# A change to a kernel

A Trainium2 kernel in raw Bass. Each change is traced through the code before it is run; then its result is given, and at the end why.

## The inputs

From the reference program:

~~~python
kernel_name = 'mk_recurrent_d2_jaxref_r8_777ed4'
~~~

The reference program's inputs, by name, type and shape:

~~~text
L0_attn_hidden_states: float32 [8, 512, 128]
L0_attn_W_qkv: float32 [2048, 128]
L0_attn_conv_w: float32 [2048, 1, 4]
L0_attn_W_z: float32 [1024, 128]
L0_attn_W_b: float32 [16, 128]
L0_attn_W_a: float32 [16, 128]
L0_attn_dt_bias: float32 [16]
L0_attn_A_log: float32 [16]
L0_attn_norm_weight: float32 [64]
L0_attn_W_out: float32 [128, 1024]
L0_ffn_ln_g: float32 [128]
L0_ffn_ln_b: float32 [128]
L0_ffn_router_w: float32 [128, 8]
L0_ffn_up_W: float32 [8, 128, 512]
L0_ffn_up_b: float32 [8, 512]
L0_ffn_down_W: float32 [8, 512, 128]
L0_ffn_down_b: float32 [8, 128]
L0_ffn_spec0_W: float32 [2, 512, 512]
L0_ffn_spec0_b: float32 [2, 512]
L0_ffn_ln0_g: float32 [2, 512]
L0_ffn_ln0_b: float32 [2, 512]
L0_ffn_spec1a_W: float32 [2, 512, 256]
L0_ffn_spec1a_b: float32 [2, 256]
L0_ffn_spec1b_W: float32 [2, 256, 512]
L0_ffn_spec1b_b: float32 [2, 512]
L0_ffn_ln1_g: float32 [2, 512]
L0_ffn_ln1_b: float32 [2, 512]
L0_ffn_spec2_W: float32 [2, 512, 512]
L0_ffn_spec2_b: float32 [2, 512]
L1_attn_ln1_w: float32 [128]
L1_attn_ln1_b: float32 [128]
L1_attn_ln2_w: float32 [128]
L1_attn_ln2_b: float32 [128]
L1_attn_q_w: float32 [128, 128]
L1_attn_q_b: float32 [128]
L1_attn_k_w: float32 [128, 128]
L1_attn_k_b: float32 [128]
L1_attn_v_w: float32 [128, 128]
L1_attn_v_b: float32 [128]
L1_attn_o_w: float32 [128, 128]
L1_attn_o_b: float32 [128]
L1_attn_in_proj_w: float32 [128, 512]
L1_attn_conv_w: float32 [256, 4]
L1_attn_conv_b: float32 [256]
L1_attn_x_proj_w: float32 [256, 40]
L1_attn_dt_w: float32 [8, 256]
L1_attn_dt_b: float32 [256]
L1_attn_A_log: float32 [256, 16]
L1_attn_D_param: float32 [256]
L1_attn_ssm_out_w: float32 [256, 128]
L1_attn_mix_weight: float32 [128]
L1_attn_ffn_w1: float32 [128, 512]
L1_attn_ffn_b1: float32 [512]
L1_attn_ffn_w2: float32 [512, 128]
L1_attn_ffn_b2: float32 [128]
L1_ffn_centroids: float32 [8, 128]
L1_ffn_ln_g: float32 [128]
L1_ffn_ln_b: float32 [128]
L1_ffn_w1: float32 [8, 128, 512]
L1_ffn_b1: float32 [8, 512]
L1_ffn_w2: float32 [8, 512, 128]
L1_ffn_b2: float32 [8, 128]
~~~

## The kernel

This version passes the check below. Parts that the changes do not touch are left out, as marked.

~~~python
from contextlib import ExitStack
import concourse.bass as bass
import numpy as np
from concourse import mybir
F32 = mybir.dt.float32
I32 = mybir.dt.int32
BF16 = mybir.dt.bfloat16
ALU = mybir.AluOpType
ACT = mybir.ActivationFunctionType
AX = mybir.AxisListType
EXP_LN = "natural_log_exp_and_others"
P = 128
H = 128
S = 512
CH = S // P
NB = 8
NT = NB * CH
NVH, NKH, DK = 16, 8, 64
NG = 4
C64 = 64
NCHUNK = S // C64
NM = NB * NCHUNK
# ... lines 23 to 47 left out
    def __init__(self, sem, names, rounds=None):
        self.sem, self.names, self.n, self.first = sem, names, 0, None
# ... lines 50 to 54 left out
    def at(self, rnd, name):
        if self.first is None:
            return self.sem, rnd * len(self.names) + self.names.index(name) + 1
        begin, names = self.first[rnd]
        return self.sem, begin + names.index(name) + 1
# ... lines 60 to 65 left out
        self.sem, self.n = sem, 0
    def up(self):
        self.n += 16
        return self.sem, 16
    def now(self):
        return self.sem, self.n
# ... lines 72 to 91 left out
    for engine in (nc.tensor, nc.scalar, nc.vector, nc.gpsimd, nc.sync):
        for sem, value in signals:
# ... lines 94 to 96 left out
def constants(C):
    nc, pool = C.nc, C.nc.gpsimd
    made = Loads(C.sem("const_made"))
    def wave():
        made.n += 1
        return made.sem
# ... lines 103 to 107 left out
    before = C.w["before"] = C.sb("before", [P, E, E])
# ... lines 109 to 114 left out
    pool.wait_ge(*made.now())
    for name, op, base, mult, step in (("ident", ALU.is_equal, 0, 1, -1), ("mask_strict", ALU.is_ge, -1, -1, 1)):
# ... lines 117 to 120 left out
    pool.wait_ge(*made.now())
    pool.memset(head_ones[0:DK, 0:DK], 1.0).then_inc(wave(), 1)
    pool.wait_ge(*made.now())
    pool.memset(head_ones[DK:P, DK:P], 1.0).then_inc(wave(), 1)
    pool.wait_ge(*made.now())
# ... lines 126 to 131 left out
    pool.wait_ge(*made.now())
    for name, src in (("ident16", ident), ("mask_neg", mask_wide)):
        C.w[name] = C.sb(name, [P, P], BF16)
        pool.tensor_copy(C.w[name][:, :], src[:, :]).then_inc(wave(), 1)
# ... lines 136 to 138 left out
def delta_constants(C, made):
    pool, w = C.nc.gpsimd, C.w
    ident = w["ident"]
    def wave():
        made.n += 1
        return made.sem
# ... lines 145 to 154 left out
    pool.wait_ge(*made.now())
# ... lines 156 to 160 left out
    pool.wait_ge(*made.now())
# ... lines 162 to 168 left out
    pool.wait_ge(*made.now())
    pool.tensor_tensor(id32[:, :], id32[:, :], ident[:, 96:128], ALU.add).then_inc(wave(), 1)
    pool.wait_ge(*made.now())
    for u in range(2):
        for mask, wide in ((mask_o, wide_o), (mask_a, wide_a)):
            pool.tensor_copy(mask[64 * u:64 * u + 64, :], wide[64 * u:64 * u + 64, 64 * u:64 * u + 64]).then_inc(wave(), 1)
        pool.wait_ge(*made.now())
# ... lines 176 to 179 left out
def load_weights(C, ins, loads, names_shapes):
    for name, shape in names_shapes:
        C.w[name] = C.sb(name, shape)
        C.nc.sync.dma_start(C.w[name][tuple(slice(None) for _ in shape)], ins[name]).then_inc(*loads.up())
# ... lines 184 to 193 left out
        self.xn_tok = sb("g_xn_tok", [P, CH, H])
# ... lines 195 to 197 left out
        self.beta, self.eg, self.kf = (sb(f"g_{n}", [NVH, S]) for n in ("beta", "eg", "kf"))
        self.g3 = [sb(f"g_g3{i}", [96, S], BF16) for i in range(2)]
        self.b3 = [sb(f"g_b3{i}", [96, S], BF16) for i in range(2)]
        self.cols = [sb(f"g_cols{i}", [P, NCHUNK, 3, NP]) for i in range(2)]
        self.dram = dram
        self.x_in = [C.loads(f"g_x_in{i}") for i in range(2)]
        self.xn_stored, self.xn_put = C.loads("g_xn_stored"), C.loads("g_xn_put")
# ... lines 205 to 209 left out
        self.pool = C.steps("g_splits", self.POOL)
# ... lines 211 to 234 left out
        self.up = sb("up")
# ... lines 236 to 243 left out
        self.at = C.sb(f"sd_at{i}", [P, NP, C64])
# ... lines 245 to 249 left out
        self.eg = [sb(f"st_eg{i}", [P, NP, C64]) for i in range(3)]
# ... lines 251 to 276 left out
        self.gates, self.half, self.solved, self.chained, self.blocks = -1, -1, [-1, -1], -1, -1
        self.centered, self.routed = False, -1
# ... lines 279 to 282 left out
def solved_through(go, m):
    return go.solved[m % 2] >= m // 2
# ... lines 285 to 289 left out
def project_pe(C, G, X, V, T, go):
# ... lines 291 to 296 left out
        go.free[n] = signal
        return go.banks[n]
    for hf in range(2 * NB):
# ... lines 300 to 303 left out
        if hf % 2 == 0:
# ... lines 305 to 308 left out
            t.then_inc(G.pe.give(b, "tr"), 1)
# ... lines 310 to 320 left out
            pe.wait_ge(*G.act.at(b, "kf"))
            for c in range(NCHUNK):
                tok = slice(c * C64, (c + 1) * C64)
                for u in range(2):
# ... lines 325 to 327 left out
                    t = pe.matmul(cols[half(u), c, 2, :], G.eg[:, c * C64 + C64 - 1:(c + 1) * C64].to_broadcast([NVH, C64]), plus,
                                  start=True, stop=True)
            t.then_inc(G.pe.give(b, "cols"), 1)
            go.gates = b
# ... lines 332 to 346 left out
        go.half = hf
        yield
def project_act(C, G, X, V, T, go):
    act, w = C.nc.scalar, C.w
    for hf in range(2 * NB):
# ... lines 352 to 354 left out
        if hf % 2 == 0:
# ... lines 356 to 358 left out
            act.activation(G.rstd[:, :], G.rstd[:, :], ACT.Exp, scale=-0.5).then_inc(G.act.give(b, "rs"), 1)
            bank = go.banks[go.take()]
            act.wait_ge(*G.pe.at(b, "tr"))
# ... lines 362 to 390 left out
            act.activation(G.eg[:, :], G.g[0:NVH, :], ACT.Exp).then_inc(G.act.give(b, "eg"), 1)
            act.wait_ge(*G.dve.at(b, "kf"))
            act.activation(G.kf[:, :], G.ta[0:NVH, :], ACT.Exp).then_inc(G.act.give(b, "kf"), 1)
# ... lines 394 to 396 left out
            if b >= 2:
                act.wait_ge(*V.dve.at(NCHUNK * (b - 1) - 1, "xp"))
                act.wait_ge(*V.pool.at(NCHUNK * (b - 1) - 2, "scd"))
                for t in T:
                    act.wait_ge(*t.dve.at(NCHUNK * (b - 1) // 2 - 1, "kd"))
            act.activation(G.cols[b % 2][:, :, :, :].rearrange("p c k a -> p (c k a)"), bank[:, 0:NCHUNK * 3 * NP],
                           ACT.Copy).then_inc(G.act.give(b, "cols"), 1)
            go.gates = b
# ... lines 405 to 423 left out
        go.half = hf
        yield
def project_dve(C, G, X, V, T, go):
    dve, w = C.nc.vector, C.w
    for hf in range(2 * NB):
# ... lines 429 to 431 left out
        if hf % 2 == 0:
            x = G.x[b % 2]
            def sig(name):
                return G.dve.give(b, name)
            def was(name):
                return G.dve.at(b, name)
            dve.wait_ge(G.x_in[b % 2].sem, 16 * (b // 2 + 1))
            for c in range(CH):
                dve.bn_stats(G.stats[:, c, :], x[:, c, :]).then_inc(sig(f"s{c}"), 1)
                dve.wait_ge(*was(f"s{c}"))
                dve.bn_aggr(G.mv[:, c, :], G.stats[:, c, :]).then_inc(sig(f"v{c}"), 1)
            dve.wait_ge(*G.act.at(b, "rs"))
# ... lines 444 to 450 stand in the diff
            yield
            go.take()
            go.take()
            yield
            for name, src, t in (("a", G.a, G.ta), ("b", G.b, G.tb)):
                dve.wait_ge(*G.act.at(b, name))
                if name == "a" and b:
                    dve.wait_ge(*G.act.at(b - 1, "kf"))
                dve.scalar_tensor_tensor(out=t[:, :], in0=src[:, :], scalar=-1.0, in1=src[:, :], op0=ALU.mult, op1=ALU.min).then_inc(sig(f"{name}abs"), 1)
# ... lines 460 to 468 left out
            if b:
                dve.wait_ge(*G.act.at(b - 1, "eg"))
# ... lines 471 to 475 left out
            dve.tensor_tensor(G.ta[0:NVH, :].rearrange("p (c t) -> p c t", t=C64), g[:, :, C64 - 1:C64].to_broadcast([NVH, NCHUNK, C64]), g,
                              ALU.subtract).then_inc(sig("kf"), 1)
            dve.wait_ge(*G.act.at(b, "beta"))
            dve.tensor_tensor(G.b[:, :], G.b[:, :], G.g[:, :], ALU.add).then_inc(sig("gb"), 1)
            yield
            go.take()
            go.gates = b
            yield
        cw = w["conv0"]
        for n, block in enumerate(BLOCKS):
            bank = go.banks[go.take()]
            dst = (X.k[i][:, n, :] if n < NG else X.q[i][:, n - NG, :]) if n < 2 * NG else X.v[i][:, n - 2 * NG, :]
# ... lines 488 to 493 left out
            dve.tensor_scalar(dst, bank[:, 3:3 + HALF], cw[:, block, 3:4], None, ALU.mult).then_inc(X.dve.give(hf, f"c{n}3"), 1)
            for j in (2, 1, 0):
                dve.wait_ge(*X.dve.at(hf, f"c{n}{j + 1}"))
                dve.scalar_tensor_tensor(out=dst, in0=bank[:, j:j + HALF], scalar=cw[:, block, j:j + 1], in1=dst,
# ... lines 498 to 504 left out
        go.half = hf
        yield
def project_pool(C, G, X, V, T, go):
# ... lines 508 to 511 left out
    for hf in range(2 * NB):
# ... lines 513 to 515 left out
        if hf % 2 == 0:
# ... lines 517 to 521 left out
            yield
            yield
            def sig(name):
# ... lines 525 to 538 stand in the diff
                    rows = quarter(k)
                    pool.tensor_tensor(src[rows, :], src[rows, :], dst[rows, :], ALU.subtract).then_inc(sig(f"{x}r{k}"), 1)
                for k in (1, 2):
                    rows = quarter(k)
                    pool.wait_ge(*was(f"{x}r{k}"))
                    pool.tensor_copy(dst[rows, :], src[rows, :]).then_inc(sig(f"{x}m{k}"), 1)
                rows = quarter(2)
                pool.wait_ge(*was(x + "m2"))
                pool.tensor_tensor(src[rows, :], src[rows, :], dst[rows, :], ALU.subtract).then_inc(sig(x + "rr"), 1)
# ... lines 548 to 557 stand in the diff
                yield
        go.half = hf
        yield
def project_sp(C, G, X, V, T, go, ins):
    sp = C.nc.sync
    for hf in range(2 * NB):
        b = hf // 2
# ... lines 565 to 575 stand in the diff
            yield
            sp.wait_ge(*G.act.at(b, "eg"))
            sp.dma_start(G.dram[b], G.eg[:, :]).then_inc(*G.stored.up())
# ... lines 579 to 584 stand in the diff
        go.half = hf
        yield
def chunk_of(m):
    b, c = m // NCHUNK, m % NCHUNK
    return b, c, (m // 4) % 2, (c % 4) * C64, c * C64
def solve_pe(C, G, X, D, T, go):
# ... lines 591 to 593 left out
    for r in range(NM // 2):
        m = 2 * r + T.n
        b, c, i, t0, s0 = chunk_of(m)
        while go.half < m // 4 or go.chained < m - 3:
            yield
        g3, b3, k, q_chan, z = G.g3[b % 2], G.b3[b % 2], X.k[i], X.q[i], D[m % 3].z
        def was(engine, name):
            pe.wait_ge(*engine.at(r, name))
        def exponents(bank, mask, rows, name):
            pe.matmul(bank[:, :], w["ident16"][:, :], w[mask][:, :].unsqueeze(1).to_broadcast([P, NP, C64]), start=True, stop=False,
                      skip_group_check=True)
            for p in range(NP):
                pe.matmul(bank[:, p * C64:(p + 1) * C64], w["pick"][:, 2 * p:2 * p + 2, :].rearrange("p u t -> p (u t)"), rows[:, s0:s0 + C64],
                          start=False, stop=False, skip_group_check=True)
            for u in range(2):
                t = pe.matmul(bank[half(u), :], g3[:, s0:s0 + C64], w["minus"][:, u, :, :].rearrange("p a t -> p (a t)"), start=False,
# ... lines 610 to 616 left out
        if m % NCHUNK < 2:
# ... lines 618 to 620 left out
        exponents(bx, "mask_a", b3, "ea")
        if r:
            pe.wait_ge(*T.act.at(r - 1, "low32"))
        exponents(by, "mask_o", g3, "eo")
# ... lines 625 to 628 left out
        for g in range(NG):
            for n, right in enumerate((k, q_chan)):
                for u in range(2):
                    t = pe.matmul(bx[half(u), (n * NG + g) * C64:(n * NG + g + 1) * C64], k[half(u), g, t0:t0 + C64], right[half(u), g, t0:t0 + C64],
# ... lines 633 to 635 left out
        for g in range(NG):
            for u in range(2):
                t = pe.matmul(by[half(u), g * C64:(g + 1) * C64], k[half(u), g, t0:t0 + C64], ident[half(u), half(u)], start=True, stop=True)
# ... lines 639 to 681 left out
        go.solved[T.n] = r
        yield
def solve_act(C, G, X, V, D, T, go):
    act = C.nc.scalar
    bx, by = T.bank
    for r in range(NM // 2):
# ... lines 688 to 690 left out
        def copy(dst, bank, name):
            act.wait_ge(*T.pe.at(r, name))
            act.activation(dst[:, :, :].rearrange("p a t -> p (a t)"), bank[:, :], ACT.Copy).then_inc(T.act.give(r, name), 1)
# ... lines 694 to 699 left out
        act.wait_ge(*T.pe.at(r, "eo"))
# ... lines 701 to 721 left out
        go.solved[T.n] = r
        yield
def solve_dve(C, G, X, V, D, T, go):
    dve = C.nc.vector
    bx, by = T.bank
    for r in range(NM // 2):
        m = 2 * r + T.n
        b, c, i, t0, s0 = chunk_of(m)
# ... lines 730 to 732 left out
        def by_key(a):
            return a[:, :, :].rearrange("p (g j) t -> p g j t", j=2)
# ... lines 735 to 744 left out
        dve.tensor_tensor(by_key(T.up), keys(bx[:, 0:256]), by_key(T.da), ALU.mult).then_inc(T.dve.give(r, "up"), 1)
# ... lines 746 to 748 left out
        dve.tensor_tensor(by_key(d.at), keys(bx[:, 256:512]), by_key(T.do), ALU.mult).then_inc(T.dve.give(r, "at"), 1)
# ... lines 750 to 752 left out
        kf = G.cols[b % 2][:, c, 1, :].rearrange("p (g j) -> p g j", j=2).unsqueeze(3).to_broadcast([P, NG, 2, DK])
        dve.tensor_tensor(by_key(d.kdec), keys(by[:, 0:256]), kf, ALU.mult).then_inc(T.dve.give(r, "kd"), 1)
# ... lines 755 to 771 left out
        go.solved[T.n] = r
        yield
def solve_pool(C, G, X, V, D, T, go):
    pool, w = C.nc.gpsimd, C.w
    for r in range(NM // 2):
# ... lines 777 to 785 left out
        for _ in range(7):
            yield
        go.solved[T.n] = r
        yield
def state_pe(C, G, X, V, D, T, O, go):
    pe, w = C.nc.tensor, C.w
    bp, bq = V.bank
    for m in range(NM):
        b, c, i, t0, s0 = chunk_of(m)
        while not solved_through(go, m):
# ... lines 796 to 805 left out
        for p in range(NP):
            out = slice(p * C64, (p + 1) * C64)
            for u in range(2):
                pe.matmul(bp[half(u), out], v[half(u), p, t0:t0 + C64], w["nid64"][half(u), :], start=True, stop=False, skip_group_check=True)
# ... lines 810 to 824 left out
        if c < NCHUNK - 1:
# ... lines 826 to 837 left out
        go.chained = m
        yield
def state_act(C, V, go):
    act = C.nc.scalar
    for m in range(NM):
        while not solved_through(go, m):
# ... lines 844 to 848 left out
        go.chained = m
        yield
def state_dve(C, G, X, V, O, go):
# ... lines 852 to 856 left out
    for m in range(NM):
        b, c, i, t0, s0 = chunk_of(m)
        while not solved_through(go, m):
# ... lines 860 to 866 left out
        if c < NCHUNK - 1:
# ... lines 868 to 878 left out
        dve.tensor_tensor(V.h[(m // 2) % 3][:, :, (m % 2) * C64:(m % 2 + 1) * C64], pairs(bq), X.sz[i][:, :, t0:t0 + C64],
                          ALU.mult).then_inc(V.dve.give(m, "h"), 1)
        go.chained = m
# ... lines 882 to 893 stand in the diff
        pool.wait_ge(V.eg_in[m % 3].sem, 32 * (m // 3 + 1))
        if m % 4 == 0:
            pool.wait_ge(*X.act.at(m // 4, "q"))
        if m >= 2:
# ... lines 898 to 903 stand in the diff
            else:
                pool.wait_ge(*V.zeroed.at(0, "s"))
            cd = G.cols[b % 2][:, c, 2, :].unsqueeze(2).to_broadcast([P, NP, C64])
            if c < 2:
# ... lines 908 to 913 stand in the diff
def state_sp(C, G, V, go):
    sp = C.nc.sync
    def fetch(m):
        b, c = m // NCHUNK, m % NCHUNK
        if m >= 3:
            sp.wait_ge(*V.pool.at(m - 3, "qd"))
        if c < 2:
            sp.wait_ge(G.stored.sem, 16 * (b + 1))
        for u in range(2):
            sp.dma_start(V.eg[m % 3][half(u), :, :],
                         G.dram[b, u:NVH:2, c * C64:(c + 1) * C64].partition_broadcast(64)).then_inc(*V.eg_in[m % 3].up())
    for m in range(NM):
        while not solved_through(go, m):
# ... lines 927 to 939 stand in the diff
def output_pe(C, V, O, go):
    pe, w = C.nc.tensor, C.w
    def into(signal):
# ... lines 943 to 945 left out
        go.free[n] = signal
        return go.banks[n]
    for n in range(NM // 2):
# ... lines 949 to 957 left out
        bank = into(O.dve.at(n, "s0"))
# ... lines 959 to 962 left out
        go.blocks = n
        yield
def output_act(C, V, O, go):
    act, w = C.nc.scalar, C.w
    for n in range(NM // 2):
# ... lines 968 to 970 left out
        for i in range(2):
# ... lines 972 to 978 left out
            act.activation(rstd, rstd, ACT.Exp, scale=-0.5).then_inc(O.act.give(n, f"rs{i}"), 1)
# ... lines 980 to 982 left out
        go.blocks = n
        yield
def output_dve(C, V, O, Z, go):
    dve = C.nc.vector
    for n in range(NM // 2):
# ... lines 988 to 996 left out
        if n == NT // 2:
            assert go.centered
            dve.wait_ge(*Z.store.now())
        dve.tensor_copy(C.s0[:, n, :], bank[:, 0:P]).then_inc(O.dve.give(n, "s0"), 1)
        go.blocks = n
        yield
def output_pool(C, V, O, go):
    pool = C.nc.gpsimd
    for n in range(NM // 2):
# ... lines 1006 to 1016 left out
        def scale(i):
            h = V.h[n % 3][:, 4 * i:4 * i + 4, :]
            pool.wait_ge(*O.act.at(n, f"rs{i}"))
# ... lines 1020 to 1031 left out
        go.blocks = n
# ... lines 1033 to 1042 left out
class Router:
    PE = ["rt", "rk"]
    ACT = ["ln", "rs"]
    DVE = (["sq", "var", "raw", "lm", "lg", "mx0", "eq0", "wt0", "at0", "on0", "mask", "mx1", "d", "eq1", "wt1", "at1", "on1", "pick"]
           + [f"base{c}" for c in range(CH)] + ["pos", "mine", "slot", "int", "nx"])
    def __init__(self, C, R, G, xn_dram):
# ... lines 1049 to 1054 stand in the diff
        self.rest = sb("rest", [P, CH, E])
        self.pick, self.pos = sb("pick", [P, CH * E]), sb("pos", [P, CH * E])
        self.one_two, self.mine = sb("one_two", [P, 2, CH * E]), sb("mine", [P, 2, CH * E])
# ... lines 1058 to 1062 left out
        def on(buf, at, n, m=1):
            part = buf[:, :, :].rearrange("p c h -> p (c h)")[:, at:at + n * m]
            return part if m == 1 else part.rearrange("p (n m) -> p n m", m=m)
        self.over, self.wide, self.hot = on(G.xn_tok, 0, E, WAYS), on(G.x[0], 0, NTILE, E), on(G.x[1], 0, NTILE, E)
# ... lines 1067 to 1073 left out
def ready_to_route(go, b):
    return go.gates >= b and go.chained >= NCHUNK * b + 1
def router_sp(C, G, M, go):
    sp = C.nc.sync
    for b in range(NB):
        while not ready_to_route(go, b):
# ... lines 1080 to 1086 stand in the diff
def router_pe(C, R, G, M, go):
    pe, w = C.nc.tensor, C.w
    def into(signal):
# ... lines 1090 to 1092 left out
        go.free[n] = signal
        return go.banks[n]
    for b in range(NB):
# ... lines 1096 to 1108 left out
        for _ in range(4):
# ... lines 1110 to 1116 left out
        go.routed = b
        yield
def router_act(C, R, G, M, go):
    act, w = C.nc.scalar, C.w
    for b in range(NB):
# ... lines 1122 to 1127 left out
        act.activation(M.rs[:, :], M.rs[:, :], ACT.Ln, bias=w["eps_ln"][:, 0:1]).then_inc(M.act.give(b, "ln"), 1)
        act.wait_ge(*M.act.at(b, "ln"))
        act.activation(M.rs[:, :], M.rs[:, :], ACT.Exp, scale=-0.5).then_inc(M.act.give(b, "rs"), 1)
        for _ in range(4):
# ... lines 1132 to 1135 left out
        go.routed = b
# ... lines 1137 to 1139 left out
def router_dve(C, R, G, M, go):
    dve, w = C.nc.vector, C.w
    for b in range(NB):
# ... lines 1143 to 1145 left out
        def sig(name):
            return M.dve.give(b, name)
# ... lines 1148 to 1161 left out
        dve.tensor_tensor(M.rs[:, :], G.rstd[:, :], G.rstd[:, :], ALU.mult).then_inc(sig("sq"), 1)
        dve.wait_ge(*was("sq"))
        dve.tensor_tensor(M.rs[:, :], M.rs[:, :], G.mv[:, :, 1], ALU.mult).then_inc(sig("var"), 1)
# ... lines 1165 to 1167 left out
        rs = M.rs[:, :].unsqueeze(2)
        dve.wait_ge(*M.act.at(b, "rs"))
        lg = M.logit[:, :, :].rearrange("p c e -> p (c e)")
        dve.wait_ge(*was("raw"))
        dve.tensor_tensor(M.logit[:, :, :], M.logit[:, :, :], rs.to_broadcast([P, CH, E]), ALU.mult).then_inc(sig("lm"), 1)
# ... lines 1173 to 1197 left out
        for c in range(CH):
# ... lines 1199 to 1201 left out
            elif b:
# ... lines 1203 to 1206 left out
        dve.wait_ge(*was("pos"))
        dve.tensor_tensor(M.mine[:, :, :], M.one_two[:, :, :], M.pos[:, :].unsqueeze(1).to_broadcast([P, 2, CH * E]), ALU.mult).then_inc(sig("mine"), 1)
        dve.wait_ge(*was("mine"))
# ... lines 1210 to 1218 stand in the diff
    dve.wait_ge(*M.last_act.at(0, "ex"))
    dve.tensor_scalar(R.weight[:, 0, :], R.weight[:, 1, :], 1.0, None, ALU.add).then_inc(M.last.give(0, "den"), 1)
    dve.wait_ge(*M.last.at(0, "den"))
# ... lines 1222 to 1225 left out
def router_pool(C, R, G, M, Z, go, routed):
    pool = C.nc.gpsimd
    for b in range(NB):
# ... lines 1229 to 1233 left out
        for _ in range(4):
# ... lines 1235 to 1237 left out
        pool.wait_ge(*M.dve.at(b, "nx"))
        if b == 0:
            pool.wait_ge(Z.cleared.sem, 16 * (E * REGION // 2048))
        for k in range(2):
# ... lines 1242 to 1249 stand in the diff
    dve, w = C.nc.vector, C.w
    plan = R.plan
    def sig(name):
        return plan.give(0, name)
    def after(name):
        dve.wait_ge(*plan.at(0, name))
# ... lines 1256 to 1261 stand in the diff
    dve.wait_ge(*M.start.at(0, "steps"))
    dve.tensor_tensor(M.over[:, :, :], M.count[:, :].unsqueeze(2).to_broadcast([P, E, WAYS]),
                      M.steps256[:, :].unsqueeze(1).to_broadcast([P, E, WAYS]), ALU.is_gt).then_inc(sig("over"), 1)
# ... lines 1265 to 1326 left out
class Centered:
    DVE = [f"{x}{k}" for k in range(4) for x in ("s0", "s1", "s2", "s3", "mean", "w0", "w1", "w2", "w3")]
    def __init__(self, C):
        self.rows = C.s0[:, NT // 2:NT, :].rearrange("p c h -> p (c h)")
# ... lines 1331 to 1336 left out
def tables_act(C, Z, ins, t_mid, t_down, routed, answered):
# ... lines 1338 to 1347 left out
    yield from clear(routed, Z.cleared)
    for e in range(E):
        cols = {0: slice(FB * F, MID_ROW), 1: slice(0, FB * F)}.get(e % 4, slice(0, MID_ROW))
        act.dma_start(t_mid[e * P:(e + 1) * P, cols], ins["t_mid"][e * P:(e + 1) * P, cols]).then_inc(*Z.copied.up())
        yield
        yield
    act.dma_start(t_down[:, 0:SMALL], ins["t_down"]).then_inc(*Z.copied.up())
# ... lines 1355 to 1358 left out
def centered_sp(C, Z, ins, t_mid, t_down, go):
    sp = C.nc.sync
# ... lines 1361 to 1364 left out
    for k in range(4):
        while go.chained < NCHUNK * k + 4:
            yield
        if k == 3:
            sp.wait_ge(*Z.store.now())
            sp.dma_start(Z.small[:, :, :], ins["t_small"]).then_inc(*Z.load.up())
            sp.dma_start(Z.rows, ins["centered_b"].partition_broadcast(P)).then_inc(*Z.load.up())
        else:
            if k:
                sp.wait_ge(*Z.store.now())
            for table, rows in parts(k, ins["t_mid"]):
                sp.dma_start(rows, table).then_inc(*Z.load.up())
# ... lines 1377 to 1382 left out
        sp.wait_ge(*Z.dve.at(0, f"w3{k}"))
        if k == 3:
            sp.dma_start(t_down.rearrange("(e p) n -> p e n", p=P)[:, :, SMALL:DOWN_ROW], Z.small[:, :, :]).then_inc(*Z.store.up())
        else:
            for table, rows in parts(k, t_mid):
                sp.dma_start(table, rows).then_inc(*Z.store.up())
# ... lines 1389 to 1395 left out
        def sig(name):
            return Z.dve.give(0, f"{name}{k}")
# ... lines 1398 to 1411 left out
    go.centered = True
def layer0_delta(C, R, ins, gate_dram, made, t_mid, t_down, routed, answered, xn_dram):
# ... lines 1414 to 1420 left out
    G, X, V, O = Gates(C, gate_dram), Channels(C), State(C, C.bank[4:6]), Output(C)
    T = [Solve(C, n, C.bank[2 * n:2 * n + 2]) for n in range(2)]
    D = [Solved(C, i) for i in range(3)]
# ... lines 1424 to 1426 left out
    M = Router(C, R, G, xn_dram)
    w["router_w"], w["down8"] = C.sb("router_w", [P, E]), C.sb("down8", [P, E])
    for name in ("router_w", "f_ln_g", "f_ln_b"):
        nc.sync.dma_start(w[name][:, :], ins[name]).then_inc(*M.load.up())
# ... lines 1431 to 1433 left out
    nc.scalar.wait_ge(*made.now())
    nc.scalar.activation(w["neg_exp_a"][:, :], w["a_log3"][:, :], ACT.Exp).then_inc(prep.give(0, "exp"), 1)
    nc.vector.wait_ge(*loaded)
    nc.vector.wait_ge(*made.now())
# ... lines 1438 to 1442 left out
    nc.tensor.wait_ge(*made.now())
    nc.tensor.wait_ge(*prep.at(0, "out"))
    nc.gpsimd.wait_ge(*made.now())
    shared = C.bank[6:8]
    go = Emitted(shared)
    in_turn([state_sp(C, G, V, go), solved_marks(T[0], go), solved_marks(T[1], go), project_sp(C, G, X, V, T, go, ins), output_marks(go),
             centered_sp(C, Z, ins, t_mid, t_down, go), router_sp(C, G, M, go)])
    go = Emitted(shared)
    in_turn([state_pool(C, G, X, V, go), *(solve_pool(C, G, X, V, D, t, go) for t in T), project_pool(C, G, X, V, T, go), output_pool(C, V, O, go),
             router_pool(C, R, G, M, Z, go, routed)])
    go = Emitted(shared)
    in_turn([state_pe(C, G, X, V, D, T, O, go), *(solve_pe(C, G, X, D, t, go) for t in T), project_pe(C, G, X, V, T, go), output_pe(C, V, O, go),
             router_pe(C, R, G, M, go)])
    go = Emitted(shared)
    in_turn([state_act(C, V, go), *(solve_act(C, G, X, V, D, t, go) for t in T), project_act(C, G, X, V, T, go), output_act(C, V, O, go),
             tables_act(C, Z, ins, t_mid, t_down, routed, answered), router_act(C, R, G, M, go)])
    go = Emitted(shared)
# ... lines 1460 to 1468 left out
        for _ in range(8):
            yield
        go.solved[T.n] = r
# ... lines 1472 to 1476 left out
        for _ in range(4):
            yield
        go.blocks = n
# ... lines 1480 to 1495 left out
        self.up_in, self.mid_in, self.down_in, self.x_in, self.put = (C.loads(f"e{n}_{name}") for name in ("up_in", "mid_in", "down_in", "x_in", "put"))
        self.tr = C.steps(f"e{n}_transposes", ["tr"])
# ... lines 1498 to 1515 left out
def tiles_pe(C, lines):
    pe, w = C.nc.tensor, C.w
    for k in TURNS:
        for X, i, stage in tiles_of(k, lines):
# ... lines 1520 to 1551 left out
            else:
                if i + 1 < PER_LINE:
                    pe.wait_ge(X.x_in.sem, 32 * (i + 2))
# ... lines 1555 to 1558 left out
                    t.then_inc(X.tr.give(i + 1, "tr"), 1)
# ... lines 1560 to 1566 left out
def tiles_act(C, lines):
    act, w = C.nc.scalar, C.w
    for k in TURNS:
        for X, i, stage in tiles_of(k, lines):
# ... lines 1571 to 1588 left out
            elif stage == 4:
# ... lines 1590 to 1593 left out
                act.activation(X.rstd[:, :], X.rstd[:, :], ACT.Exp, scale=X.small(ROOT)).then_inc(X.act.give(i, "rs"), 1)
# ... lines 1595 to 1598 left out
            elif stage == 5 and i + 1 < PER_LINE:
                act.wait_ge(*X.tr.at(i + 1, "tr"))
                act.activation(X.n_chan[:, :], X.a[:, 0:TILE], ACT.Identity, bias=w["f_ln_b"][:, 0:1],
                               scale=w["f_ln_g"][:, 0:1]).then_inc(X.act.give(i + 1, "nc"), 1)
def tiles_dve(C, lines):
# ... lines 1604 to 1608 left out
    for k in TURNS:
        turn = list(tiles_of(k, lines))
        for X, i, stage in turn:
            if stage == 4:
                dve.wait_ge(*X.act.at(i, "rs"))
# ... lines 1614 to 1623 left out
            elif stage == 5 and i >= 0:
                dve.wait_ge(*X.act.at(i, "g3"))
# ... lines 1626 to 1628 left out
        for X, i, stage in turn:
# ... lines 1630 to 1633 left out
            elif stage == 3:
                for m, made in enumerate(("ba", "bb")):
                    bank = (X.a, X.b)[m]
                    dve.wait_ge(*X.pe.at(i, made))
# ... lines 1638 to 1650 left out
def tiles_pool(C, R, lines, tables, routed, answered):
    pool = C.nc.gpsimd
    t_up, t_mid, t_down = tables
    def at(index):
        return bass.IndirectOffsetOnAxis(ap=index, axis=0)
    def weights(X, i, dst, table, loads):
        t = X.n + NLINE * i
        pool.indirect_dma_start(out=dst[:, :], out_offset=None, in_=table, in_offset=at(R.table_i[:, t:t + 1])).then_inc(*loads.up())
    def rows(X, i):
        t = X.n + NLINE * i
        for c in range(2):
            pool.indirect_dma_start(out=X.x[:, c, :], out_offset=None, in_=routed, in_offset=at(R.source_i[:, t, c:c + 1])).then_inc(*X.x_in.up())
# ... lines 1663 to 1667 left out
    for k in TURNS:
        for X, i, stage in tiles_of(k, lines):
# ... lines 1670 to 1676 left out
            elif stage == 5:
                if i + 2 < PER_LINE:
                    pool.wait_ge(*X.tr.at(i + 1, "tr"))
                    rows(X, i + 2)
                if i >= 0:
                    t = X.n + NLINE * i
                    pool.wait_ge(*X.dve.at(i, "out"))
                    for c in range(2):
                        pool.indirect_dma_start(out=answered, out_offset=at(R.target_i[:, t, c:c + 1]),
                                                in_=X.out[:, c, :], in_offset=None).then_inc(*X.put.up())
# ... lines 1687 to 1706 left out
def between_pool(C, R, Y, answered):
    pool, w = C.nc.gpsimd, C.w
    def gathers(b):
        if b >= 2:
            pool.wait_ge(*Y.dve.at(b - 2, f"b{CH - 1}"))
        for k in range(2):
            for c in range(CH):
                t = b * CH + c
                pool.indirect_dma_start(out=Y.rows[b % 2][:, k * CH + c, :], out_offset=None, in_=answered,
                                        in_offset=bass.IndirectOffsetOnAxis(ap=R.slot[:, k, t:t + 1], axis=0)).then_inc(*Y.got[b % 2].up())
    gathers(0)
    gathers(1)
    for b in range(NB):
# ... lines 1720 to 1726 left out
        pool.tensor_tensor(Y.rstd[b % 2][:, :, :], var[:, :, :], w["minus_half"][:, :].unsqueeze(1).to_broadcast([P, 2, CH]),
                           ALU.pow).then_inc(Y.pool.give(b, "rs"), 1)
        if b + 2 < NB:
            gathers(b + 2)
def between_act(C, L, Y, loaded):
    act, w = C.nc.scalar, C.w
    act.wait_ge(*loaded)
    for b in range(NB + 1):
# ... lines 1735 to 1737 left out
        if b:
            bank = C.bank[6 + (b - 1) % 2]
            act.wait_ge(*Y.pe.at(b - 1, "tr"))
# ... lines 1741 to 1745 left out
def between_pe(C, Y, loaded):
    pe, w = C.nc.tensor, C.w
    pe.wait_ge(*loaded)
    for b in range(NB + 1):
        if b < NB:
# ... lines 1751 to 1755 left out
            t.then_inc(Y.pe.give(b, "tr"), 1)
# ... lines 1757 to 1762 left out
def between_dve(C, R, L, Y):
    dve = C.nc.vector
    for b in range(NB + 2):
# ... lines 1766 to 1780 left out
        if 0 < b <= NB:
            n = (b - 1) % 2
            dve.wait_ge(*Y.pool.at(b - 1, "rs"))
            if b >= 3:
                dve.wait_ge(*Y.pe.at(b - 3, "tr"))
# ... lines 1786 to 1791 left out
        if b < NB:
            stats, mv = Y.stats[b % 2], Y.mv[b % 2]
            dve.wait_ge(*Y.act.at(b, "silu"))
            dve.tensor_tensor(acc, acc, C.s0[:, blocks, :], ALU.mult).then_inc(Y.dve.give(b, "mul"), 1)
# ... lines 1796 to 1807 left out
def layer0_mixture(C, R, L, ins, x_in, tables, routed, answered, xn_dram, x1_dram):
# ... lines 1809 to 1813 left out
    Y = Between(C, X, xn)
# ... lines 1815 to 1842 left out
        self.routed = C.loads("scattered")
        self.spilled, self.x_back = C.loads("x_spilled"), C.loads("x_back")
def layer1_weights(C, ins):
# ... lines 1846 to 1853 left out
    for name in ("v_b", "o_b", "mix", "ffn_b2"):
        w[name] = C.sb(name, [P, H])
        nc.sync.dma_start(w[name][:, :], ins[name].partition_broadcast(P)).then_inc(*loads.up())
# ... lines 1857 to 1947 left out
        for _ in range(go.units):
# ... lines 1949 to 1951 left out
def attention_pe(C, A, Z, T, go):
# ... lines 1953 to 1969 left out
        go.projected = b
        yield
    def end(t, n):
        if n == 1:
# ... lines 1974 to 1976 left out
            last.then_inc(A.end_pe.give(t, "tr"), 1)
# ... lines 1978 to 2059 left out
    go.attended = NB - 1
def attention_act(C, R, A, Z, T, go):
# ... lines 2062 to 2077 left out
        go.projected = b
        yield
    def end(t, n):
        b, i = t // CH, t % CH
        if n == 0:
            act.wait_ge(*A.pe.at(t, f"o{i}"))
            if t:
                act.wait_ge(*A.end_pe.at(t - 1, "tr"))
# ... lines 2086 to 2124 left out
    go.attended = NB - 1
def attention_dve(C, A, Z, T, go):
# ... lines 2127 to 2142 left out
        go.projected = b
        yield
    def end(t, n):
        if n == 1:
            dve.wait_ge(*A.end_pe.at(t, "tr"))
# ... lines 2148 to 2181 left out
    go.attended = NB - 1
# ... lines 2183 to 2194 left out
        go.projected = b
# ... lines 2196 to 2224 left out
    for _ in range(3):
        yield
    go.attended = NB - 1
# ... lines 2228 to 2255 left out
        at = b * DS + n
        i = at % self.N_ROWS
        return self.rows[i], (self.rows_in[i].sem, 16 * (at // self.N_ROWS + 1))
def state_space_sp(C, Z, bc_dram):
    sp = C.nc.sync
    for b in range(NB):
        sp.wait_ge(*Z.prep_act.at(b, "dbc"))
        sp.dma_start(bc_dram[b].rearrange("k n s -> (k n) s"), Z.dbc[DTR:DTR + 2 * DS, :]).then_inc(*Z.stored.up())
        sp.wait_ge(*Z.stored.now())
        for n in range(DS):
            rows, (sem, value) = Z.rows_of(b, n)
            if b * DS + n >= Z.N_ROWS:
                old_b, old_n = (b, n - Z.N_ROWS) if n >= Z.N_ROWS else (b - 1, n - Z.N_ROWS + DS)
                sp.wait_ge(*Z.dve.at(old_b, f"m{old_n}"))
            sp.dma_start(rows[:, :, :], bc_dram[b, :, n, :].partition_broadcast(P)).then_inc(sem, 16)
# ... lines 2271 to 2281 left out
        go.free = Z.prep_act.at(b, left)
# ... lines 2283 to 2297 left out
        go.prepared = b
def prepare_act(C, A, Z, go):
    act, w, bank = C.nc.scalar, C.w, C.bank[7]
    for b in range(NB):
# ... lines 2302 to 2304 left out
        for turn in range(PREP_TURNS):
# ... lines 2306 to 2321 left out
            elif turn in (9, 10):
                m = turn - 9
                act.wait_ge(*Z.prep_pe.at(b, f"dt{m}"))
                if b >= 2:
                    act.wait_ge(*Z.act.at(b - 2, f"a{DS - 1}_{m}"))
# ... lines 2327 to 2333 left out
        go.prepared = b
# ... lines 2335 to 2340 left out
        def sig(name):
            return Z.prep_dve.give(b, name)
# ... lines 2343 to 2367 left out
        go.prepared = b
# ... lines 2369 to 2374 left out
        go.prepared = b
# ... lines 2376 to 2386 left out
        go.fed = b
# ... lines 2388 to 2425 left out
    go.scanned = NB - 1
    yield
def scan_act(C, Z, go):
    act, w, bank = C.nc.scalar, C.w, C.bank[7]
    for b in range(NB):
        while go.prepared < b:
            yield
        def decays(n):
# ... lines 2434 to 2439 left out
            for m in range(DB):
                act.activation(Z.da[n % 2][:, m, m:], Z.dt[b % 2][:, m, m:], ACT.Exp,
                               scale=w["neg_a1"][:, m, n:n + 1]).then_inc(Z.act.give(b, f"a{n}_{m}"), 1)
# ... lines 2443 to 2459 left out
    go.scanned = NB - 1
    yield
def scan_dve(C, Z, T, go):
# ... lines 2463 to 2469 left out
    for b in range(NB):
# ... lines 2471 to 2490 left out
        for n in range(DS):
# ... lines 2492 to 2499 left out
            rows, _ = Z.rows_of(b, n)
# ... lines 2501 to 2506 left out
    go.scanned = NB - 1
# ... lines 2508 to 2524 left out
    go.scanned = NB - 1
# ... lines 2526 to 2555 left out
        go.free = T.dve.at(b, "x2")
# ... lines 2557 to 2564 left out
        go.free = T.act.at(b, "nc")
# ... lines 2566 to 2579 left out
        go.free = T.dve.at(b, "end")
# ... lines 2581 to 2610 left out
        for _ in range(FB + 4):
# ... lines 2612 to 2636 left out
        for _ in range(FB + 1):
# ... lines 2638 to 2698 left out
        go.free = G.dve.at(x, "rank")
# ... lines 2700 to 2706 left out
    go.free = G.last.at(0, "pos")
# ... lines 2708 to 2713 left out
    for _ in range((E - 1) * (4 * ROUNDS + 2) + 2):
# ... lines 2715 to 2717 left out
        at = bass.IndirectOffsetOnAxis(ap=R.slot_i[:, n:n + 1], axis=0)
# ... lines 2719 to 2751 left out
        def sig(name):
            return G.dve.give(x, name)
# ... lines 2754 to 2831 left out
    A, Z, T, G = Attention(C), StateSpace(C), Tail(C), Selection(C)
    for engine in (nc.tensor, nc.scalar, nc.vector, nc.gpsimd):
# ... lines 2834 to 2837 left out
    go = Stage1()
    in_turn([attention_pe(C, A, Z, T, go), feed(C, R, A, Z, go, nc.tensor), units(scan_pe(C, A, Z, go), go),
             prepare_pe(C, A, Z, go), tail_pe(C, A, Z, T, go), selection_pe(C, G, go)])
    go = Stage1()
    in_turn([attention_act(C, R, A, Z, T, go), feed(C, R, A, Z, go, nc.scalar), units(scan_act(C, Z, go), go),
             prepare_act(C, A, Z, go), tail_act(C, A, Z, T, go)])
    go = Stage1()
    in_turn([attention_pool(C, A, Z, T, go), feed(C, R, A, Z, go, nc.gpsimd), units(scan_pool(C, Z, go), go),
             prepare_pool(go), tail_pool(C, T, go), selection_pool(C, R, G, routed, order)])
    go = Stage1()
# ... lines 2848 to 2870 left out
def experts1_sp(C, R, X, routed, order, x1_dram):
    sp = C.nc.sync
# ... lines 2873 to 2971 left out
def layer1_experts(C, R, ins, outs, routed, answered, order, x1_dram):
# ... lines 2973 to 2990 left out
    act, dve, sp = C.nc.scalar, C.nc.vector, C.nc.sync
# ... lines 2992 to 3011 left out
def build(nc, ins, outs):
    with ExitStack() as whole:
# ... lines 3014 to 3017 left out
        made = constants(C)
        gate_dram = nc.dram_tensor("gate_scratch", [NB, NVH, S], F32).ap()
        routed = nc.dram_tensor("routed", [NT * P, H], F32).ap()
# ... lines 3021 to 3028 left out
        C.s0 = C.sb("s0", [P, NT, H])
# ... lines 3030 to 3037 left out
        R = Layer1(C)
        x_in = [C.loads(f"x_in{b}") for b in range(NB)]
# ... lines 3040 to 3075 left out
    up, mid, down = np.zeros((E, P, UP_ROW), np.float32), np.zeros((E, P, MID_ROW), np.float32), np.zeros((E, P, SMALL), np.float32)
# ... lines 3077 to 3127 left out
def kernel(**inputs):
# ... lines 3129 to 3133 left out
    ins = {k[3:]: nc.dram_tensor(k, v.shape, F32, kind="ExternalInput").ap() for k, v in arrays.items()}
# ... lines 3135 to 3137 left out
~~~

## The check

Each version is built for the chip and then run in the instruction-level simulator with its race detector on. The run must end, and the outputs must be finite and agree with the reference within bounds. A version can fail by a data race, a semaphore race, a deadlock, NaN or inf, wrong values, a read of memory that it has not written, or a refusal by the build. The simulator fills memory that was never written with NaN and refuses most reads of bytes that still belong to an earlier tile. The race detector takes semaphore waits and drains, with what follows from them, as order. Queue order serves between TensorE's matmuls and transposes, except in the row-tile case below; on another engine it does not order a compute instruction's write after an earlier compute instruction's read, whatever the distance. It also counts as data races, when nothing orders them, two engines on one PSUM bank and 32-partition quadrant, reads included; two matmuls from different row tiles of one tiling mode into one bank and quadrant; and two Pool instructions in which different Q7 cores both read or both write the same 16 partitions, the cores being counted from each operand's start partition. A wait on an engine's compute instruction covers its earlier compute instructions. Most reads of SBUF or PSUM bytes last written under another tensor's name are refused, padding included.

## Change 1, to the kernel above

~~~diff
--- before.py
+++ after.py
@@ -444,7 +444,8 @@
             for c in range(CH):
                 if c == 0 and b:
                     assert go.routed == b - 1
-                    dve.wait_ge(G.xn_put.sem, 16 * 2 * CH * b)
+                    dve.wait_ge(G.xn_stored.sem, 16 * b)
+                    dve.wait_ge(*G.pe.at(b - 1, "tr"))
                 dve.tensor_scalar(G.xn_tok[:, c, :], x[:, c, :], G.mv[:, c, 0:1], G.rstd[:, c:c + 1],
                                   ALU.subtract, ALU.mult).then_inc(sig(f"n{c}"), 1)
             go.take()
@@ -525,14 +526,7 @@
                 return G.pool.give(b, name)
             def was(name):
                 return G.pool.at(b, name)
-            for x, src, dst, made in (("g", G.g, G.g3[b % 2], "kf"), ("b", G.b, G.b3[b % 2], "gb")):
-                pool.wait_ge(*G.dve.at(b, made))
-                if x == "g":
-                    pool.wait_ge(*G.act.at(b, "eg"))
-                    pool.wait_ge(*G.dve.at(b, "gb"))
-                    if b >= 2:
-                        for t in T:
-                            pool.wait_ge(*t.pe.at(NCHUNK * (b - 1) // 2 - 1, "eo"))
+            def split(x, src, dst):
                 pool.tensor_copy(dst[:, :], src[:, :]).then_inc(sig(x + "hi"), 1)
                 pool.wait_ge(*was(x + "hi"))
                 for k in (1, 2):
@@ -548,10 +542,17 @@
                 pool.wait_ge(*was(x + "rr"))
                 pool.tensor_copy(dst[rows, :], src[rows, :]).then_inc(sig(x + "lo"), 1)
                 pool.wait_ge(*was(x + "lo"))
+            pool.wait_ge(*G.act.at(b, "eg"))
+            pool.wait_ge(*G.dve.at(b, "gb"))
+            if b >= 2:
+                for t in T:
+                    pool.wait_ge(*t.pe.at(NCHUNK * (b - 1) // 2 - 1, "eo"))
+            split("g", G.g, G.g3[b % 2])
             yield
             go.take()
             go.gates = b
             yield
+            split("b", G.b, G.b3[b % 2])
         for n in range(20):
             go.take()
             if n % 2:
@@ -565,11 +566,8 @@
         while go.chained < 4 * hf - 5:
             yield
         if hf % 2 == 0:
-            for n in ((0, 1) if b == 0 else (b + 1,)):
-                if n < NB:
-                    if n >= 2:
-                        sp.wait_ge(*G.dve.at(n - 2, f"n{CH - 1}"))
-                    sp.dma_start(G.x[n % 2][:, :, :], ins["x"][n].rearrange("(c p) h -> p c h", p=P)).then_inc(*G.x_in[n % 2].up())
+            for n in (0, 1) if b == 0 else ():
+                sp.dma_start(G.x[n % 2][:, :, :], ins["x"][n].rearrange("(c p) h -> p c h", p=P)).then_inc(*G.x_in[n % 2].up())
             yield
             yield
             yield
@@ -579,6 +577,10 @@
             yield
             go.gates = b
             yield
+        elif 0 < b < NB - 1:
+            assert go.routed >= b - 1
+            sp.wait_ge(G.xn_put.sem, 16 * 2 * CH * b)
+            sp.dma_start(G.x[(b + 1) % 2][:, :, :], ins["x"][b + 1].rearrange("(c p) h -> p c h", p=P)).then_inc(*G.x_in[(b + 1) % 2].up())
         for n in range(20):
             if n % 2:
                 yield
@@ -882,12 +884,11 @@
         yield
 def state_pool(C, G, X, V, go):
     pool = C.nc.gpsimd
-    for m in range(NM):
+    grown = -1
+    def by_key(a):
+        return a[:, :, :].rearrange("p (g j) t -> p g j t", j=2)
+    def grow(m):
         b, c, i, t0, s0 = chunk_of(m)
-        while not solved_through(go, m):
-            yield
-        def by_key(a):
-            return a[:, :, :].rearrange("p (g j) t -> p g j t", j=2)
         def of_key(a):
             return a[:, :, t0:t0 + C64].unsqueeze(2).to_broadcast([P, NG, 2, C64])
         eg = V.eg[m % 3]
@@ -898,6 +899,14 @@
             pool.wait_ge(*V.pe.at(m - 2, "o"))
         pool.tensor_tensor(by_key(V.kg[m % 2]), of_key(X.k[i]), by_key(eg), ALU.mult).then_inc(V.pool.give(m, "kg"), 1)
         pool.tensor_tensor(by_key(V.qd[m % 2]), of_key(X.q[i]), by_key(eg), ALU.mult).then_inc(V.pool.give(m, "qd"), 1)
+    for m in range(NM):
+        b, c, i, t0, s0 = chunk_of(m)
+        while not solved_through(go, m):
+            yield
+        if grown < m:
+            grow(m)
+            grown = m
+        next_in = m + 1 < NM and go.gates >= (m + 1) // NCHUNK
         if c < NCHUNK - 1:
             if m:
                 pool.wait_ge(*V.dve.at(m - 1, "s"))
@@ -908,6 +917,9 @@
                 pool.wait_ge(*G.act.at(b, "cols"))
             pool.tensor_tensor(V.scd[:, :, :], V.s[m % 2][:, :, :], cd, ALU.mult).then_inc(V.pool.give(m, "scd"), 1)
         yield
+        if next_in and solved_through(go, m + 1):
+            grow(m + 1)
+            grown = m + 1
         yield
         go.chained = m
         yield
@@ -927,13 +939,14 @@
             yield
         if m == 0:
             fetch(0)
-        yield
-        yield
-        if m + 1 < NM and (m + 1) % NCHUNK:
+        next_in = m + 1 < NM and go.gates >= (m + 1) // NCHUNK
+        if next_in:
             fetch(m + 1)
+        yield
+        yield
         go.chained = m
         yield
-        if m + 1 < NM and (m + 1) % NCHUNK == 0:
+        if m + 1 < NM and not next_in:
             while go.gates < (m + 1) // NCHUNK:
                 yield
             fetch(m + 1)
@@ -1049,6 +1062,7 @@
         def sb(name, shape, dtype=F32):
             return C.sb(f"m_{name}", shape, dtype)
         self.xn_dram = xn_dram
+        self.nx = G.x
         self.rs = sb("rs", [P, CH])
         self.logit = sb("logit", [P, CH, E])
         self.order, self.at = sb("order", [P, CH, E]), sb("at", [P, CH])
@@ -1080,7 +1094,7 @@
             yield
         sp.wait_ge(*G.dve.at(b, f"n{CH - 1}"))
         sp.dma_start(M.xn_dram[b].rearrange("(c p) h -> p c h", p=P), G.xn_tok[:, :, :]).then_inc(*G.xn_stored.up())
-        for _ in range(6):
+        for _ in range(13):
             yield
         go.routed = b
         yield
@@ -1210,9 +1224,7 @@
         dve.tensor_reduce(M.slot_f[:, :, :], M.mine[:, :, :].rearrange("p k (c e) -> p k c e", c=CH), AX.X, ALU.add).then_inc(sig("slot"), 1)
         dve.wait_ge(*was("slot"))
         dve.tensor_copy(R.slot[:, :, blocks], M.slot_f[:, :, :]).then_inc(sig("int"), 1)
-        dve.wait_ge(G.xn_stored.sem, 16 * (b + 1))
-        dve.wait_ge(*G.pe.at(b, "tr"))
-        dve.tensor_tensor(G.xn_tok[:, :, :], G.xn_tok[:, :, :], rs.to_broadcast([P, CH, H]), ALU.mult).then_inc(sig("nx"), 1)
+        dve.tensor_tensor(M.nx[b % 2][:, :, :], G.xn_tok[:, :, :], rs.to_broadcast([P, CH, H]), ALU.mult).then_inc(sig("nx"), 1)
         yield
         go.routed = b
         yield
@@ -1242,8 +1254,8 @@
             for c in range(CH):
                 t = b * CH + c
                 pool.indirect_dma_start(out=routed, out_offset=bass.IndirectOffsetOnAxis(ap=R.slot[:, k, t:t + 1], axis=0),
-                                        in_=G.xn_tok[:, c, :], in_offset=None).then_inc(*G.xn_put.up())
-            yield
+                                        in_=M.nx[b % 2][:, c, :], in_offset=None).then_inc(*G.xn_put.up())
+                yield
         go.routed = b
         yield
 def plan_dve(C, R, G, M):
@@ -1256,6 +1268,8 @@
     per = [P, NTILE, E]
     two = [P, NTILE, 2]
     dve.wait_ge(G.xn_put.sem, 16 * 2 * NT)
+    dve.wait_ge(G.xn_stored.sem, 16 * NB)
+    dve.wait_ge(*G.pe.at(NB - 1, "tr"))
     dve.tensor_tensor(M.count[:, :], M.base[:, NT, :], M.base[:, 0, :], ALU.subtract).then_inc(sig("count"), 1)
     yield
     after("count")
~~~

### Trace

1. Hunks in order.
 - project_dve: n0(b) waits `G.xn_stored` ≥ 16b and `G.pe` "tr" of b-1, no longer `G.xn_put`.
 - project_pool: the g split is followed by two yields, then the b split; G.g, G.b, g3, b3.
 - project_sp: G.x loads for batches 2 to 7 move to odd halves behind `G.xn_put`.
 - state_pool: kg and qd of chunk m+1 may be issued during chunk m; V.kg, V.qd, V.eg.
 - state_sp: fetch(m+1) moves earlier.
 - Router: `self.nx = G.x`; router_sp yields 13 times, not 6.
 - router_dve: nx goes to `M.nx[b % 2]`, and two waits go.
 - router_pool: scatters read `M.nx[b % 2]`, with a yield per scatter.
 - plan_dve: two new waits.

2. xn_tok. Its readers are the store(b-1) from SP, the PE transposes and `nx`(b-1) on Vector; the scatters no longer read it. The first two are covered by `dve.wait_ge(G.xn_stored.sem, 16 * b)` and `dve.wait_ge(*G.pe.at(b - 1, "tr"))`. Is nx(b-1), a read on the same engine, ordered before n0(b)'s write? Queue order alone does not serve. The emission assert `go.routed == b - 1` puts nx(b-1) ahead of n0(b), and no yield is printed between bn_stats and n0, so nx(b-1) is also ahead of s0(b). Vector then executes `dve.wait_ge(*was(f"s{c}"))` for s0(b), which covers its earlier instructions. Closed by that wait.

3. xn_stored count: at b=1 the wait is 16, at b=7 it is 112. Store b is issued only after n3(b), itself after the wait for 16b, so no later store can meet it early. The plan's 16*8 = 128 is the final total.

4. nx(b) reads xn_tok and writes G.x[b%2]. RAW on n3(b), and WAR on bn_stats and n0 to n3 reading x: `dve.wait_ge(*was("slot"))` waits on a later Vector instruction and covers them all. The removed store and transpose waits guarded an in-place write to xn_tok; now those are two reads beside a third read. The operands are SBUF fp32 [P, CH, H], as before. x(b) was loaded under the same tensor before the overwrite, so no foreign name is involved.

5. Scatter of b reads G.x[b%2] after `pool.wait_ge(*M.dve.at(b, "nx"))`. The load into that buffer is load b+2, issued at b'=b+1 after xn_put ≥ 16*8*(b+1). For b'=1: load 2 into G.x[0] after 128, all eight scatters of batch 0. For b'=4: load 5 into G.x[1] after 512, batches 0 to 3. For b'=6: load 7 after 768. `0 < b < NB - 1` gives loads 2 to 7, each once; 0 and 1 come at the start. The x_in values stay 16*(b//2+1).

6. Can scatters of batch b fill the count 128b before batch b-1 is done? The old n0 wait prevented this and is gone. SP's wait is emitted once chained ≥ 4*(2b+1)-5 = 8b-1 and half 2b is done. If the half ends later, chunk 8b cannot begin: its solve needs `go.half` ≥ 2b and takes several rounds. If chunk 8b-1 chains later, project_sp runs after state_sp in the same round, before state_sp reaches m=8b. Thus fetch(8b+1) stands behind SP's wait. On Pool, the router of b needs chained ≥ 8b+1, so the wait on eg_in for chunk 8b+1 precedes its scatters. Fetch data lands only after SP's wait, hence scatters of b are issued after 128b was met. No increment substitution for b=1..6. The plan's 1024 is 8*128, the whole total.

7. This leaves a loop to test: can SP's wait for the scatters of b-1 block a fetch that Pool needs first? Fetches behind SP's wait start at chunk 8b at the earliest. Pool's router of b-1 starts at chained ≥ 8b-7; it yields 4 times, perhaps once in the hidden lines, then 8 times, about 13 rounds. Chunks 8b-6 to 8b-1 take at least 3 rounds each, 18 in all, plus solve waits. The scatters are thus emitted before grow(8b). The `assert go.routed >= b - 1` on SP has the same 18 rounds against 13 yields. Scatters also need nx(b-1), whose Vector emission rounds do not change. Extra scatter yields lie after that wait. No cycle appears.

8. Vector needs x(b+1) at half 2b+2, emitted at chained ≥ 8b+3. Load b+1 depends on scatters of b-1, hence nx(b-1), which the assert places before n0(b). The dependency points backward on every queue. Batch 0's clear wait depends on tables_act.

9. Gate splits. The g call waits "eg" and "gb"; gb follows kf on Vector, so dropping the direct kf wait loses nothing. "eo" of the older batch follows "ea" on PE in program order, so it covers b3 too before the later b split. Step order stays all g names, then all b names. `go.gates = b` now precedes the b split on Pool by one yield. The only printed work that can enter is for chunks below 8b or scatters of b-1, since solves of 8b need half 2b, set after the split. b3 consumers on other engines wait in left-out lines, whose step names are unchanged.

10. Early grow. For m=0: kg(0), qd(0), scd(0), one yield, then kg(1), qd(1). For m=7 no scd, and chunk 8 follows only when gates ≥ 1 and solve 8 is emitted. For m=63, `m + 1 < NM` stops it. The order kg, qd, scd per chunk holds, so the shared step values are right. kg[(m+1)%2] was last read by chunk m-1, and grow(m+1) waits `V.pe.at(m - 1, "o")`. The inputs have the same eg_in and "q" waits. `grown` is assigned in state_pool itself and not inside grow, so scope is sound. PE emits "o" of m-1 one iteration before Pool's wait, and it depends on kg of m-1 and older scd, already queued.

11. Early fetch. fetch(m+1) writes V.eg[(m+1)%3], last read by chunk m-2, and waits `V.pool.at(m - 2, "qd")`; at m=2 that is qd(0). When next_in is false, only a batch boundary, the later branch fetches it, so each chunk is fetched once. `go.gates` ≥ (m+1)//8 means the gate store is already queued, and stored ≥ 16*(b+1) then orders the DRAM read. Increments of V.eg_in for chunk m+3 follow qd(m), so 32*(m//3+1) cannot be met by a later fetch.

12. Plan. M.over lies on xn_tok, M.wide and M.hot on G.x. `G.xn_put` at 1024 covers all G.x reads, and through Pool's nx waits covers nx(7)'s read of xn_tok. The added stored and "tr" waits cover the other two readers. No buffer is added. Further aliases in the left-out Router lines cannot be judged.

13. Forecast: the riskiest new access is load b+1 over G.x while scatters may read it. `sp.wait_ge(G.xn_put.sem, 16 * 2 * CH * b)` closes it, with step 6 showing that the count is exact. Emission timing in left-out lines is the residual risk, chiefly a deadlock. No printed line yields a fault; the version is expected to pass.

Verdict before the run: it passes the check (chance of passing: 80 in 100).

### Result

The version failed with a data race.

~~~text
RaceCondition: Serialization hazard (Pool instruction with Q7 core 2 reading SBUF partitions 32-47 then Pool instruction with Q7 core 0 reading SBUF partitions 32-47): the earlier instruction completes at semaphore $107 >= 128 and engine Pool has only waited for $107 >= 0 when the current instruction issues; two Q7 cores both reading, or both writing, the same 16 SBUF partitions at the same time can corrupt data and hang the Pool engine (seen on trn2 hardware). Make the Pool engine wait for the earlier instruction's completion before it issues the current one.
Earlier instruction:
I-530 :  PL DMACopy out=[dt.float32@routed0_set:[[128, 32768], [1, 128]]] in=[dt.float32@g_x0_set+384:[[512, 128], [1, 128]], dt.int32@r_slot_set+35:[[64, 128], [1, 1]], R[Pool_last_index_528]] queue=qPoolDynamic mode=Copy oob_is_err=True cce_op=AluOpType.bypass single_packet=False ant_dge_precooked=False  update:S[g_xn_put]+=16
Current instruction:
I-542 :  PL TensorTensor wait:S[g_splits]>=15 out=[dt.float32@g_g_set+16384:[[512, 32], [1, 512]]] in=[dt.float32@g_g_set+16384:[[512, 32], [1, 512]], dt.bfloat16@g_g31_set+16384:[[512, 32], [1, 512]]] op=AluOpType.subtract  update:S[g_splits]++1
~~~

## Trying a fix

Both cores named are Pool's. I-530 reads `r_slot` column 35, k=1 and t=3: the last scatter of batch 0, the eighth, so it completes at `g_xn_put` 128. I-542 is step "gr1" of batch 1: it starts at partition 32, so its core 0 reads the partitions that core 2 reads for the scatter's indices. Earlier, `dve.wait_ge(G.xn_put.sem, 16 * 2 * CH * b)` stood before n0(b) on Vector, and Pool's wait for gb(b) carried that order to the split. Change 1 replaced that line; Pool's own count is therefore 0. A repair must make Pool wait for its already issued scatters. The b split has the same slip, and scatters can enter at the yields between; a wait inside `split` serves both and leaves Vector free.

~~~diff
--- before.py
+++ after.py
@@ -528,4 +528,6 @@
                 return G.pool.at(b, name)
             def split(x, src, dst):
+                if b:
+                    pool.wait_ge(*G.xn_put.now())
                 pool.tensor_copy(dst[:, :], src[:, :]).then_inc(sig(x + "hi"), 1)
                 pool.wait_ge(*was(x + "hi"))
~~~

`now()` counts exactly the scatters that Pool has queued, so the wait covers each earlier index read and cannot await an unissued scatter. Later scatters stand behind it, so none substitutes in its count. In the other direction, the closing wait on "lo" finishes each split before a following scatter. Batch 0 is skipped, where nothing has been scattered. The remaining risk is a second fault behind this one: an aliased buffer or emission timing in left-out lines. Chance of passing: 77 in 100.

The patched version deadlocked.

~~~text
DeadlockException: Deadlock detected!
simulate(): machine quiescent with 45 timeline(s) still parked — deadlock:
  core 0 I-1678: parked on SemWait { wait: SyncWait { sync_type: semaphore, id: 122, ant_name: Some("st_vectors"), wait_mode: sem_ge_imm, wait_value: Some(180), wait_reg: None }, receive_overhead_ns: 8 }
  core 0 I-28250: parked on DeviceAcquire { device: Engine { engine: PE, component: WAIT_STAGE }, role: OTHER, parts: DeviceParts { mask: 65535, mode: 0 } }
  core 0 I-28250: parked on SemWait { wait: SyncWait { sync_type: semaphore, id: 131, ant_name: Some("s0_vectors"), wait_mode: sem_ge_imm, wait_value: Some(244), wait_reg: None }, receive_overhead_ns: 29 }
  core 0 I-28251: parked on DeviceAcquire { device: Engine { engine: PE, component: WAIT_STAGE }, role: OTHER, parts: DeviceParts { mask: 65535, mode: 0 } }
[cut]
~~~

### A second try, on top of the first

The first fault no longer shows; its order cannot cause this, since the scatters awaited are already queued. The message, cut, shows I-1678 parked on `st_vectors` ≥ 180 and I-28250, at a PE stage, on `s0_vectors` ≥ 244: both await Vector. I-1678 is likely Pool's wait for "h" in batch 7. In `plan_dve` Vector waits for `G.xn_put` ≥ 1024, all eight scatters of batch 7. Change 1 put `yield` after each scatter, eight rounds instead of two, so this wait for "h" enters between them. That "h" likely stands behind the plan's wait on Vector: a cycle, absent in earlier batches. The repair must queue the last batch's scatters as early as before; delaying the plan would shift hidden lines.

~~~diff
--- before.py
+++ after.py
@@ -1258,5 +1258,6 @@
                 pool.indirect_dma_start(out=routed, out_offset=bass.IndirectOffsetOnAxis(ap=R.slot[:, k, t:t + 1], axis=0),
                                         in_=M.nx[b % 2][:, c, :], in_offset=None).then_inc(*G.xn_put.up())
-                yield
+                if b < NB - 1 or c == CH - 1:
+                    yield
         go.routed = b
         yield
~~~

Batch 7 yields after four scatters and after eight, the spacing of the passing kernel, while batches 0 to 6 keep the change. State and project generators on Pool keep their number of yields, so the last scatter again precedes the chunk that needs Vector past the plan's wait. Early kg and qd add waits for PE "o" and the fetch, which do not appear to need that point. The cut message and a possible later race remain the risks. Chance of passing: 77 in 100.

The patched version passed the check.

The pass confirms both hunks together: the data race no longer shows in the first try's run, and the deadlock is gone in the second. That I-1678 is Pool's wait for "h" in batch 7, and that this "h" stands behind the plan's wait on Vector, stay guesses at left-out lines. The yield hunk was not run alone, and the patched version was not run on a chip. Pool gives up overlap of its splits with queued scatters, and batch 7 the yield per scatter.

## Why change 1 failed

Two rules decide. The check counts cores from each operand's start partition, so two Pool instructions over the same 16 partitions need a wait between them if different cores both read, or both write, there. Before the change, Vector's wait before n0(b) reached Pool through `kf` and `gb`.

The second rule: an engine executes its queue in emission order, so an instruction that another engine awaits must not stand behind a wait that needs that engine's later work. The two yields per batch kept the last scatters early enough before the change; which later Vector step closes the loop rests on left-out emission.

The hazard is real on trn2. The message does not say which operand of the scatter core 2 reads, and the Trainium skill's DMA page puts descriptor generation on cores 0-1; that disagreement stays open, and the first try's words "for the scatter's indices" are an inference.

The trace in hindsight. Step 9 failed by omission, not in its sentence "gb follows kf on Vector, so dropping the direct kf wait loses nothing." What was lost lay further back, in the `G.xn_put` wait before n0(b). Step 2 examined the removal of that wait for `xn_tok`, and step 6 for the scatter count, but neither for Pool's later compute instructions. Step 9 even wrote that scatters of b-1 can be emitted around the splits, but compared only emission order and did not apply the check's rule on two Q7 cores.

The printed code pointed to it, though the body of `quarter` is left out: the scatter's operands `M.nx[b % 2][:, c, :]` and `R.slot[:, k, t:t + 1]` start at partition 0, while the split takes `src[rows, :]` with `rows = quarter(k)` for k in (1, 2).

For the deadlock, step 7 set aside the added yields with "Extra scatter yields lie after that wait", and step 12 took 1024 as a count without asking what Pool queues before the last scatter. Step 13 named a deadlock from emission timing as the residual risk, which held, but "No printed line yields a fault" falls. The patched version restores the order on Pool and the old yields of batch 7.

To carry over. When a change replaces a wait on one engine, list what that wait also ordered on other engines through later semaphores. On Pool, look at any two instructions that no longer have a wait between them and that both read, or both write, the same 16 partitions: operands that start at different partitions can put different cores there. When a change adds yields between instructions that another engine awaits, check which waits can now enter between them.
